# A change to a kernel

A Trainium2 kernel in Tile. Each change is traced through the code before it is run; then its result is given, and at the end why.

## The inputs

From the reference program:

~~~python
kernel_name = 'mk_xattn_ffn_d4_seqx_r8_c1eb67'
~~~

The reference program's inputs, by name, type and shape:

~~~text
x: float32 [4, 256, 256]
ctx_2048: float32 [4, 1601, 256]
pos_BxS2: int32 [4, 1601]
itok_BxS_4096_4607: int32 [4, 256]
L0_xattn_W_qkv: float32 [768, 256]
L0_xattn_W_o: float32 [256, 256]
L0_xattn_beta_q: float32 []
L0_xattn_beta_k: float32 []
L0_xattn_gate: float32 []
L0_xattn_log_tau: float32 []
L0_ffn_W1: float32 [8, 256, 512]
L0_ffn_b1: float32 [8, 512]
L0_ffn_W2: float32 [8, 512, 512]
L0_ffn_b2: float32 [8, 512]
L0_ffn_W3: float32 [8, 512, 256]
L0_ffn_b3: float32 [8, 256]
L0_ffn_Wg: float32 [256, 8]
L0_ffn_bg: float32 [8]
L1_xattn_Wq: float32 [2048, 256]
L1_xattn_Wk: float32 [512, 256]
L1_xattn_Wv: float32 [512, 256]
L1_xattn_Wo: float32 [256, 2048]
L1_xattn_q_norm_w: float32 [128]
L1_xattn_k_norm_w: float32 [128]
L1_ffn_weight: float32 [256, 256]
L1_ffn_scale_weight: float32 [256]
L1_ffn_bias: float32 [256]
L2_xattn_q_w: float32 [256, 256]
L2_xattn_q_b: float32 [256]
L2_xattn_k_w: float32 [256, 256]
L2_xattn_k_b: float32 [256]
L2_xattn_v_w: float32 [256, 256]
L2_xattn_v_b: float32 [256]
L2_xattn_k_img_w: float32 [256, 256]
L2_xattn_k_img_b: float32 [256]
L2_xattn_v_img_w: float32 [256, 256]
L2_xattn_v_img_b: float32 [256]
L2_xattn_o_w: float32 [256, 256]
L2_xattn_o_b: float32 [256]
L2_xattn_norm_q_w: float32 [256]
L2_xattn_norm_k_w: float32 [256]
L2_xattn_norm_k_img_w: float32 [256]
L2_ffn_Wg: float32 [256, 8]
L2_ffn_W1: float32 [8, 256, 352]
L2_ffn_W3: float32 [8, 256, 352]
L2_ffn_W2: float32 [8, 352, 256]
L2_ffn_sw1: float32 [256, 352]
L2_ffn_sw3: float32 [256, 352]
L2_ffn_sw2: float32 [352, 256]
L3_xattn_Wq: float32 [256, 2048]
L3_xattn_Wk: float32 [256, 512]
L3_xattn_Wv: float32 [256, 512]
L3_xattn_Wo: float32 [2048, 256]
L3_xattn_q_norm_w: float32 [128]
L3_xattn_k_norm_w: float32 [128]
L3_ffn_w_gate: float32 [256, 8]
L3_ffn_w_gate_up: float32 [8, 256, 256]
L3_ffn_w_down: float32 [8, 128, 256]
L3_ffn_w_sh_gate_up: float32 [256, 1024]
L3_ffn_w_sh_down: float32 [512, 256]
~~~

## The kernel

This version passes the check below. Parts that the changes do not touch are left out, as marked.

~~~python
# ... lines 1 to 5 stand in the diff
from concourse._compat import with_exitstack
from concourse.masks import make_identity, make_upper_triangular
F32 = mybir.dt.float32
I32 = mybir.dt.int32
AF = mybir.ActivationFunctionType
ALU = mybir.AluOpType
AX = mybir.AxisListType
P = 128
B = 4
S = 256
D = 256
NC_ = 2
NJ = B * S // P
NCTX = 1601
IMG = 257
TXT = NCTX - IMG
E = 8
TOPK0 = 54
KVH, GRP, HD = 4, 4, 128
NH2, HD2 = 16, 16
# ... lines 26 to 29 left out
CAP = B * S // E
H2C = [(0, 128), (128, 128), (256, 96)]
THETA = 10000.0
LOWEST = -3.4e38
MAGIC = 12582912.0
PI = math.pi
PI_IN = 3.1415925
PI2_A = 6.28125
PI2_B = 0.0019340515136718750
PI2_C = 2.0 * PI - PI2_A - PI2_B
def chunks(n):
    return [(o, min(P, n - o)) for o in range(0, n, P)]
@with_exitstack
def kernel_body(ctx: ExitStack, tc: tile.TileContext, A, out: bass.AP):
# ... lines 44 to 51 stand in the diff
    def ps_tr():
        return psA.tile([P, 512], F32, tag="tr", name="tr")
    def ps_acc():
# ... lines 55 to 62 stand in the diff
        turn[0] += 1
        if e == "v":
            nc.vector.tensor_copy(o, i)
        else:
            nc.scalar.copy(o, i)
    X = []
    for j in range(NJ):
        xj = pp.tile([P, D], F32, tag=f"x{j}", name=f"x{j}")
        nc.sync.dma_start(xj, A["x"][j * P : (j + 1) * P, :])
        X.append(xj)
    ident = pp.tile([P, P], F32, tag="ident", name="ident")
    make_identity(nc, ident)
    mhalf = pp.tile([P, E], F32, tag="mhalf", name="mhalf")
    nc.gpsimd.memset(mhalf, -0.5)
    revi = pp.tile([P, E], F32, tag="revi", name="revi")
    nc.gpsimd.iota(revi, [[-1, E]], base=E, channel_multiplier=0, allow_small_or_imprecise_dtypes=True)
    cst = pp.tile([P, 72], F32, tag="cst", name="cst")
    nc.sync.dma_start(cst, A["consts"])
    hmask, invf = cst[:, 0:8], cst[:, 8:72]
    def rsqrt(dst, src, mul, eps, n, k):
        t = small([P, E], "rsq_t")
        nc.vector.tensor_scalar(t[:n, :k], src, mul, eps, ALU.mult, ALU.add)
        nc.gpsimd.tensor_tensor(dst, t[:n, :k], mhalf[:n, :k], ALU.pow)
    def layernorm(nat=None):
        halves = []
        for hf in range(2):
            xt = pp.tile([P, NC_, 512], F32, tag="xlnT", name="xlnT", bufs=3)
            for pr in range(2):
                ps = ps_tr()
                pv = ps.rearrange("p (c t) -> p c t", c=NC_)
                for tt in range(2):
                    j = hf * 4 + pr * 2 + tt
                    st = small([P, 6], "bnst")
                    nc.vector.bn_stats(st, X[j])
                    mv = small([P, 2], "bnmv")
                    nc.vector.bn_aggr(mv, st)
                    rstd = small([P, 1], "rstd")
                    rsqrt(rstd, mv[:, 1:2], 1.0, 1e-5, P, 1)
                    xl = nat[j] if nat is not None else small([P, D], "xl", 2)
                    nc.vector.tensor_scalar(xl, X[j], mv[:, 0:1], rstd, ALU.subtract, ALU.mult)
                    for c in range(NC_):
                        nc.tensor.transpose(pv[:, c, tt * P : (tt + 1) * P], xl[:, c * P : (c + 1) * P], ident)
                evac(xt[:, :, pr * S : (pr + 1) * S], pv)
            halves.append(xt)
        return halves
# ... lines 108 to 114 stand in the diff
        nc.vector.tensor_tensor(X[j], ps, X[j], ALU.add)
    def bc(ap, n):
        return ap.unsqueeze(2).to_broadcast([P, NJ, n])
    def router(pool, xT, wg, bias=None):
        ps = ps_acc()
        pv = ps[:, 0 : NJ * E].rearrange("p (j e) -> p j e", e=E)
        for j in range(NJ):
            for c in range(NC_):
                nc.tensor.matmul(pv[:, j, :], xtok(xT, j, c), wg[:, c, :], start=(c == 0), stop=(c == NC_ - 1))
        lg = pool.tile([P, NJ, E], F32, tag="lg", name="lg")
        if bias is None:
            nc.vector.tensor_copy(lg, pv)
        else:
            nc.vector.tensor_tensor(lg, pv, bias.unsqueeze(1).to_broadcast([P, NJ, E]), ALU.add)
        mx = small([P, NJ], "rt_mx")
        nc.vector.tensor_reduce(mx, lg, AX.X, ALU.max)
        nc.vector.tensor_tensor(lg, lg, bc(mx, E), ALU.subtract)
        nc.scalar.activation(lg, lg, AF.Exp)
        s = small([P, NJ], "rt_s")
        nc.vector.tensor_reduce(s, lg, AX.X, ALU.add)
        nc.vector.reciprocal(s, s)
        pr = pool.tile([P, NJ, E], F32, tag="probs", name="probs")
        nc.vector.tensor_tensor(pr, lg, bc(s, E), ALU.mult)
        return pr
    def first_max(pool, p, tag):
        mx = small([P, NJ], tag + "_m")
        nc.vector.tensor_reduce(mx, p, AX.X, ALU.max)
        oh = pool.tile([P, NJ, E], F32, tag=tag, name=tag)
        nc.vector.tensor_tensor(oh, p, bc(mx, E), ALU.is_equal)
        nc.vector.tensor_tensor(oh, oh, revi.unsqueeze(1).to_broadcast([P, NJ, E]), ALU.mult)
        w = small([P, NJ], tag + "_w")
        nc.vector.tensor_reduce(w, oh, AX.X, ALU.max)
        nc.vector.tensor_tensor(oh, oh, bc(w, E), ALU.is_equal)
        return mx, oh
    def top2(pool, p):
        m1, o1 = first_max(pool, p, "oh1")
        rest = pool.tile([P, NJ, E], F32, tag="rest", name="rest")
        nc.vector.scalar_tensor_tensor(
            rest.rearrange("p j e -> p (j e)"), o1.rearrange("p j e -> p (j e)"), -2.0,
            p.rearrange("p j e -> p (j e)"), ALU.mult, ALU.add,
        )
        m2, o2 = first_max(pool, rest, "oh2")
        nc.vector.tensor_tensor(o1, o1, o2, ALU.add)
        nc.vector.tensor_tensor(o1, o1, p, ALU.mult)
        return m1, m2, o1
    def topk_attention(xT):
        with (
            tc.tile_pool(name="l0a", bufs=2) as pool,
            tc.tile_pool(name="l0a1", bufs=1) as one,
        ):
            w = wslot()
            nc.sync.dma_start(w[:, 0:1024], A["l0a_w"])
            wq = w[:, 0:512].rearrange("p (c o) -> p c o", c=NC_)
            wo = w[:, 512:1024].rearrange("p (c o) -> p c o", c=NC_)
            sc4 = one.tile([P, 4], F32, tag="sc4", name="sc4")
            nc.sync.dma_start(sc4, A["l0a_s"].partition_broadcast(P))
# ... lines 171 to 173 left out
            nc.scalar.activation(al, sc4[:, 0:1], AF.Exp, scale=-1.0)
            nc.scalar.activation(tau, sc4[:, 1:2], AF.Exp)
            nc.vector.tensor_scalar_add(al, al, 1.0)
            nc.vector.reciprocal(al, al)
            nc.vector.tensor_scalar(coef, al, -1.0, 1.0, ALU.mult, ALU.add)
            nc.vector.tensor_tensor(coef, coef, sc4[:, 3:4], ALU.mult)
            nc.vector.tensor_tensor(al, al, sc4[:, 2:3], ALU.mult)
            nc.vector.tensor_tensor(coef, coef, al, ALU.add)
            nc.vector.tensor_scalar(coef, coef, D**-0.5, tau, ALU.mult, ALU.mult)
            ch = chunks(NCTX)
            for b in range(B):
                ctxT = load_ctxT(b)
# ... lines 186 to 191 left out
                QT = pool.tile([P, NC_, S], F32, tag="QT", name="QT")
# ... lines 193 to 202 left out
                PT = pool.tile([P, len(ch), S], F32, tag="PT", name="PT")
                rs = []
                for tt in range(2):
                    sc = pool.tile([P, NCTX], F32, tag="sc", name="sc")
                    for o in range(0, NCTX, 1024):
                        wd = min(1024, NCTX - o)
                        st = ps_sc()
# ... lines 210 to 220 left out
                    src = sc
                    for r in range(rounds):
                        nc.vector.max(m8[:, r, :], src)
                        if r < rounds - 1:
                            nc.vector.match_replace(work, m8[:, r, :], src, LOWEST)
                            src = work
                    last = TOPK0 - 1
                    thr = m8[:, last // 8, last % 8 : last % 8 + 1]
                    nm = small([P, 1], "nm")
# ... lines 230 to 256 left out
    def transpose_rows(src, ch, dst, engines):
        for c0 in range(0, len(ch), 4):
            group = ch[c0 : c0 + 4]
            ps = ps_tr()
            pv = ps.rearrange("p (c t) -> p c t", c=4)
            for i, (o, n) in enumerate(group):
                nc.tensor.transpose(pv[:n, i, :], src[:, o : o + n], ident)
            full = sum(n == P for _, n in group)
            if full:
                evac(dst(c0, c0 + full, P), pv[:, 0:full, :], engines)
            if full < len(group):
                n = group[-1][1]
                evac(dst(c0 + full, c0 + full + 1, n), pv[:n, full : full + 1, :], engines)
    def dense_moe(xT):
        with (
            tc.tile_pool(name="l0f", bufs=2) as pool,
            tc.tile_pool(name="l0f1", bufs=1) as one,
        ):
# ... lines 275 to 283 left out
            _, _, comb = top2(one, probs)
# ... lines 285 to 312 left out
    def gqa(xT, key, rope):
        ch = chunks(NCTX + (S if rope else 0))
        nk, nch = ch[-1][0] + ch[-1][1], len(ch)
        lead = S // P if rope else 0
        with (
            tc.tile_pool(name=key, bufs=2) as pool,
            tc.tile_pool(name=key + "1", bufs=1) as one,
        ):
# ... lines 321 to 326 left out
            wo = wos.rearrange("p (h o) -> p h o", h=KVH * GRP)
            nw = one.tile([P, 2, HD], F32, tag="nw", name="nw")
# ... lines 329 to 332 left out
            state = {}
# ... lines 334 to 359 left out
            def heads(src, n, m, wn, tab):
                sq = pool.tile([P, 4, HD], F32, tag="sq", name="sq")
                nc.scalar.activation(sq[:n, :m, :], src, AF.Square)
                ss = small([P, 4], "ss")
                nc.vector.tensor_reduce(ss[:n, :m], sq[:n, :m, :], AX.X, ALU.add)
                rs = small([P, 4], "rs")
                rsqrt(rs[:n, :m], ss[:n, :m], 1.0 / HD, 1e-6, n, m)
                nx = pool.tile([P, 4, HD], F32, tag="nx", name="nx")
                for i in range(m):
                    nc.vector.scalar_tensor_tensor(
                        nx[:n, i, :], src[:, i, :], rs[:n, i : i + 1], wn[:n, :], ALU.mult, ALU.mult
                    )
                if not rope:
                    return nx
                cos, sin = tab
                t2 = pool.tile([P, 4, HD], F32, tag="sq", name="t2")
                for half in range(2):
                    nc.gpsimd.tensor_tensor(
                        t2[:n, :m, half * 64 : half * 64 + 64], nx[:n, :m, 64 - half * 64 : 128 - half * 64],
                        sin, ALU.mult,
                    )
                for half, op in ((0, ALU.subtract), (1, ALU.add)):
                    hs = slice(half * 64, half * 64 + 64)
                    nc.vector.tensor_tensor(nx[:n, :m, hs], nx[:n, :m, hs], cos, ALU.mult)
                    nc.vector.tensor_tensor(nx[:n, :m, hs], nx[:n, :m, hs], t2[:n, :m, hs], op)
                return nx
            def produce(u):
# ... lines 387 to 391 left out
                ctxT = state["ctxT"]
                KT = pool.tile([P, nk], F32, tag="KT", name="KT")
                V = pool.tile([P, nch, HD], F32, tag="V", name="V")
                QT = pool.tile([P, 2, GRP * P], F32, tag="QT", name="QT")
                state[u] = (KT, V, QT)
                for c0 in range(0, nch, 2):
# ... lines 398 to 403 left out
                    for i, (o, _) in enumerate(group):
                        for c in range(NC_):
                            if c0 + i < lead:
                                lhs = xtok(xT, b * 2 + c0 + i, c)
                            else:
                                lhs = ctxT[:, c, o - lead * P : o - lead * P + n]
# ... lines 410 to 416 left out
                    tr = ps_tr()
# ... lines 418 to 421 left out
                for tt in range(2):
# ... lines 423 to 435 left out
                    tr = ps_tr()
# ... lines 437 to 439 left out
            def scores(u, tt, g):
                KT, _, QT = state[u]
                mx = small([P, 2], "mx")
                tiles = []
                for s, o in enumerate(range(0, nk, 1024)):
                    wd = min(1024, nk - o)
                    st = ps_sc()
                    for k in range(0, wd, 512):
                        n = min(512, wd - k)
                        nc.tensor.matmul(
                            st[:, k // 512, :n], QT[:, tt, g * P : (g + 1) * P], KT[:, o + k : o + k + n],
                            start=True, stop=True,
                        )
                    flat = st.rearrange("p a b -> p (a b)")[:, :wd]
                    nc.vector.tensor_reduce(mx[:, s : s + 1], flat, AX.X, ALU.max)
                    tiles.append((o, wd, flat))
                nm = small([P, 1], "nm")
                nc.vector.tensor_reduce(nm, mx, AX.X, ALU.max, negate=True)
                pe = pool.tile([P, nk], F32, tag="pe", name="pe")
                sums = small([P, 2], "sums")
                for s, (o, wd, flat) in enumerate(tiles):
                    nc.scalar.activation(
                        pe[:, o : o + wd], flat, AF.Exp, bias=nm, accum_out=sums[:, s : s + 1]
                    )
                rz = small([P, 1], "rz")
                nc.vector.tensor_reduce(rz, sums, AX.X, ALU.add)
                nc.vector.reciprocal(rz, rz)
                nc.gpsimd.tensor_scalar(pe, pe, rz, 1.0, ALU.mult, ALU.mult)
                return pe
            def finish(u, tt, g, pe):
                b, kv = divmod(u, KVH)
                _, V, _ = state[u]
                if g == 0:
                    state["PT"] = one.tile([P, nch, GRP * P], F32, tag="PT", name="PT")
                PT = state["PT"]
                transpose_rows(pe, ch, lambda c0, c1, n: PT[:n, c0:c1, g * P : (g + 1) * P], "aav")
                if g < GRP - 1:
                    return
                ps = ps_acc()
                for k, (o, n) in enumerate(ch):
                    nc.tensor.matmul(ps, V[:n, k, :], PT[:n, k, :], start=(k == 0), stop=(k == nch - 1))
                OT = pool.tile([P, GRP * P], F32, tag="OT", name="OT")
                evac(OT, ps)
                ps = ps_acc()
                for i in range(GRP):
                    nc.tensor.matmul(
                        ps[:, :D], OT[:, i * P : (i + 1) * P], wo[:, kv * GRP + i, :],
                        start=(i == 0), stop=(i == GRP - 1),
                    )
                residual(b * 2 + tt, ps[:, :D])
            units = B * KVH
            for _ in produce(0):
                pass
            steps = [(u, tt, g) for u in range(units) for tt in range(2) for g in range(GRP)]
            ahead = iter(())
            pe = scores(*steps[0])
            for i, step in enumerate(steps):
                if i % 8 == 0:
                    ahead = produce(step[0] + 1) if step[0] + 1 < units else iter(())
                next(ahead, None)
                if i % 8 == 7:
                    for _ in ahead:
                        pass
                nxt = scores(*steps[i + 1]) if i + 1 < len(steps) else None
                if i % 8 < 5:
                    next(ahead, None)
                finish(*step, pe)
                pe = nxt
                if step[1:] == (1, GRP - 1):
                    del state[step[0]]
    def linear(xT):
        with tc.tile_pool(name="l1f", bufs=1) as one:
            w = wslot()
            nc.sync.dma_start(w[:, 0:512], A["l1f_w"])
            wt = w[:, 0:512].rearrange("p (c o) -> p c o", c=NC_)
            sb = one.tile([P, 2, D], F32, tag="sb", name="sb")
            nc.sync.dma_start(sb, A["l1f_sb"].partition_broadcast(P))
            ws = one.tile([P, NC_, D], F32, tag="ws", name="ws")
            nc.vector.tensor_tensor(ws, wt, sb[:, 0, :].unsqueeze(1).to_broadcast([P, NC_, D]), ALU.mult)
            for j in range(NJ):
                ps = ps_acc()
                for c in range(NC_):
                    nc.tensor.matmul(ps[:, :D], xtok(xT, j, c), ws[:, c, :], start=(c == 0), stop=(c == NC_ - 1))
                nc.gpsimd.tensor_tensor(X[j], X[j], sb[:, 1, :], ALU.add)
                residual(j, ps[:, :D])
    def image_text(xT):
        ch = chunks(NCTX)
# ... lines 527 to 565 stand in the diff
                    parts = [[(0, n, wtx)], [(0, half, wtx), (half, n, wim)], [(0, n, wim)]][kind]
                    for lo, hi, wt in parts:
# ... lines 568 to 670 stand in the diff
        gv = g[:n, :wd]
        if len(dst.shape) == 3:
            gv = gv.rearrange("p (c t) -> p c t", c=dst.shape[1])
        nc.scalar.activation(gv, psg, AF.Silu)
        nc.vector.tensor_tensor(dst, psu, gv, ALU.mult)
    def capacity_moe(xT, nat):
        with (
            tc.tile_pool(name="l2f", bufs=2) as pool,
            tc.tile_pool(name="l2f1", bufs=1) as one,
        ):
            wg = one.tile([P, NC_, E], F32, tag="wg", name="wg")
            nc.sync.dma_start(wg, A["l2f_wg"])
            shw = wslot()
            nc.sync.dma_start(shw[:, 0:2176], A["l2f_sw"])
# ... lines 685 to 695 left out
            nc.gpsimd.iota(slot, [[1, CAP]], base=0, channel_multiplier=0, allow_small_or_imprecise_dtypes=True)
            probs = router(one, xT, wg)
            gate, oh = first_max(one, probs, "oh1")
            ps = ps_acc()
            pv = ps[:, 0 : NJ * E].rearrange("p (j e) -> p j e", e=E)
            for j in range(NJ):
                for i in range(j + 1):
                    nc.tensor.matmul(pv[:, j, :], tri if i == j else ones, oh[:, i, :], start=(i == 0), stop=(i == j))
            place = one.tile([P, NJ, E], F32, tag="place", name="place")
            nc.vector.tensor_tensor(place, pv, oh, ALU.mult)
            nc.vector.tensor_scalar_add(place, place, -1.0)
            seat = one.tile([P, NJ, E, CAP], F32, tag="seat", name="seat")
            for j in range(NJ):
                nc.vector.tensor_tensor(
                    seat[:, j], slot.unsqueeze(1).to_broadcast([P, E, CAP]),
                    place[:, j, :].unsqueeze(2).to_broadcast([P, E, CAP]), ALU.is_equal,
                )
            xd = one.tile([P, NC_, E * CAP], F32, tag="xd", name="xd")
            for c in range(NC_):
                for k in range(2):
                    ps = ps_acc()
                    for j in range(NJ):
                        nc.tensor.matmul(
                            ps, nat[j][:, c * P : (c + 1) * P],
                            seat[:, j, k * 4 : (k + 1) * 4, :].rearrange("p e s -> p (e s)"),
                            start=(j == 0), stop=(j == NJ - 1),
                        )
                    evac(xd[:, c, k * 512 : (k + 1) * 512], ps)
            oe = one.tile([P, E, D], F32, tag="oe", name="oe")
            for e in range(E):
                w = wslot()
                nc.sync.dma_start(w[:, 0:2176], A["l2f_w"][e])
                w1, w3, w2 = views(w)
                hT = pool.tile([P, 3, CAP], F32, tag="hT", name="hT")
                pg, pu = ps_acc(), ps_acc()
                for ps, wt in ((pg, w1), (pu, w3)):
                    for hc, (o, n) in enumerate(H2C):
# ... lines 733 to 737 left out
                gated(pool, hT[:, 0:2, :], pg[:, 0:S].rearrange("p (c t) -> p c t", c=2),
                      pu[:, 0:S].rearrange("p (c t) -> p c t", c=2))
# ... lines 740 to 745 left out
            s1, s3, s2 = views(shw)
            for hf in range(2):
# ... lines 748 to 756 left out
                for t in range(4):
                    ps = ps_tr()
                    for hc, (o, n) in enumerate(H2C):
# ... lines 760 to 762 left out
                    residual(hf * 4 + t, ps[:, :D])
            for j in range(NJ):
                sT = pool.tile([P, E, P], F32, tag="sT", name="sT")
                for k in range(2):
                    tr = ps_tr()
                    for i in range(4):
                        nc.tensor.transpose(tr[:, i * P : (i + 1) * P], seat[:, j, k * 4 + i, :], ident)
                    evac(sT[:, k * 4 : (k + 1) * 4, :].rearrange("p e t -> p (e t)"), tr)
                ps = ps_acc()
                for e in range(E):
                    nc.tensor.matmul(ps[:, :D], sT[:, e, :], oe[:, e, :], start=(e == 0), stop=(e == E - 1))
                nc.vector.scalar_tensor_tensor(X[j], ps[:, :D], gate[:, j : j + 1], X[j], ALU.mult, ALU.add)
    def shared_moe(xT):
        with (
            tc.tile_pool(name="l3f", bufs=2) as pool,
            tc.tile_pool(name="l3f1", bufs=1) as one,
        ):
            wg = one.tile([P, NC_, E], F32, tag="wg", name="wg")
            nc.sync.dma_start(wg, A["l3f_wg"])
            ws = []
            for k in range(2):
                w = wslot()
                nc.sync.dma_start(w[:, 0:3072].rearrange("p (e f) -> p e f", e=4), A["l3f_w"][:, k * 4 : (k + 1) * 4, :])
                ws += [w[:, i * 768 : (i + 1) * 768] for i in range(4)]
            shw = wslot()
            nc.sync.dma_start(shw[:, 0:3072], A["l3f_sw"])
            probs = router(one, xT, wg)
            m1, m2, comb = top2(one, probs)
            nc.vector.tensor_tensor(m1, m1, m2, ALU.add)
            nc.vector.reciprocal(m1, m1)
            nc.vector.tensor_tensor(comb, comb, bc(m1, E), ALU.mult)
            parts = []
            for e in range(E):
                gu = ws[e][:, 0:512].rearrange("p (c f) -> p c f", c=2)
                parts.append(([(gu[:, :, 0:I3], gu[:, :, I3:])], [ws[e][:, 512:768]], e))
            sgu = shw[:, 0:2048].rearrange("p (c f) -> p c f", c=2)
            parts.append((
# ... lines 800 to 803 left out
            for gus, downs, e in parts:
                for hf in range(2):
                    acts = pool.tile([P, len(gus), 512], F32, tag=f"act{len(gus)}", name="acts")
                    for i, (wgt, wup) in enumerate(gus):
                        pg, pu = ps_acc(), ps_acc()
                        for ps, wt in ((pg, wgt), (pu, wup)):
                            for c in range(NC_):
                                nc.tensor.matmul(ps, wt[:, c, :], xT[hf][:, c, :], start=(c == 0), stop=(c == NC_ - 1))
                        gated(pool, acts[:, i, :], pg, pu)
                    for t in range(4):
                        j = hf * 4 + t
                        ps = ps_tr()
                        for i, wd in enumerate(downs):
                            nc.tensor.matmul(
                                ps[:, :D], acts[:, i, t * P : (t + 1) * P], wd, start=(i == 0), stop=(i == len(downs) - 1)
                            )
                        if e is None:
                            residual(j, ps[:, :D])
                            nc.sync.dma_start(out[j * P : (j + 1) * P, :], X[j])
                        else:
# ... lines 824 to 839 stand in the diff
    if c * P != k:
        w = np.concatenate([w, np.zeros((c * P - k, n), w.dtype)])
    return w.reshape(c, P, n).transpose(1, 0, 2).reshape(P, c * n)
def _layout(np, a):
    cat = np.concatenate
    r = {"x": a["x"].reshape(B * S, D)}
    ctx = a["ctx_2048"]
    ctx = cat([ctx[:, IMG:], ctx[:, :IMG]], 1)
    r["ctx"] = ctx
    r["ctxT"] = ctx.reshape(B, NCTX, NC_, P).transpose(0, 3, 2, 1)
    pos = a["pos_BxS2"]
    pos = cat([a["itok_BxS_4096_4607"], pos[:, IMG:], pos[:, :IMG]], 1)
    n = -(-pos.shape[1] // P) * P
    pos = cat([pos, np.zeros((B, n - pos.shape[1]), pos.dtype)], 1)
    r["pos"] = pos.reshape(B, n // P, P).transpose(0, 2, 1)
    cst = np.zeros((P, 72), np.float32)
    cst[np.arange(P), np.arange(P) // HD2] = HD2**-0.5
# ... lines 857 to 867 left out
    for key, name in (("l1a", "L1_xattn_"), ("l3a", "L3_xattn_")):
        g = lambda k: a[name + k]
        wq, wk, wv, wo = (g(k).T if key == "l1a" else g(k) for k in ("Wq", "Wk", "Wv", "Wo"))
# ... lines 871 to 873 left out
        r[key + "_wo"] = _fold(np, wo)
# ... lines 875 to 878 left out
    both = lambda p: cat([g(p[0]).T, g(p[1]).T], 1)
    r["l2a_w"] = cat(
# ... lines 881 to 883 left out
    r["l2a_kvp"] = np.stack(
# ... lines 885 to 896 left out
def kernel(**inputs):
    import numpy as _np
    import concourse.bacc as _bacc
    import concourse.tile as _tile
    from concourse.bass_utils import run_bass_kernel_spmd as _run
    nc = _bacc.Bacc("TRN2", target_bir_lowering=False, num_devices=1)
    arrays, args = {}, {}
    for name, v in _layout(_np, {k: _np.asarray(v) for k, v in inputs.items()}).items():
        arrays[f"in_{name}"] = v
        args[name] = nc.dram_tensor(f"in_{name}", v.shape, mybir.dt.from_np(v.dtype), kind="ExternalInput").ap()
    out = nc.dram_tensor("out_0", (B * S, D), F32, kind="ExternalOutput").ap()
# ... lines 908 to 911 left out
~~~

## The check

Each version is built for the chip and then run in the instruction-level simulator with its race detector on. The run must end, and the outputs must be finite and agree with the reference within bounds. A version can fail by a data race, a semaphore race, a deadlock, NaN or inf, wrong values, a read of memory that it has not written, or a refusal by the build. The simulator fills memory that was never written with NaN and refuses most reads of bytes that still belong to an earlier tile. Tile gives a tile its slot at its first write; tiles of one tag take their slots in the order in which the code first writes them, while other ready work may be reordered; a deadlock over slots is found when the kernel is built.

## Change 1, to the kernel above

~~~diff
--- before.py
+++ after.py
@@ -1,5 +1,5 @@
 import math
-from contextlib import ExitStack
+from contextlib import ExitStack, contextmanager
 import concourse.bass as bass
 import concourse.tile as tile
 from concourse import mybir
@@ -44,8 +44,6 @@
     nc = tc.nc
     pp = ctx.enter_context(tc.tile_pool(name="persist", bufs=1))
     sm = ctx.enter_context(tc.tile_pool(name="small", bufs=4))
-    wring = ctx.enter_context(tc.tile_pool(name="wring", bufs=3))
-    cpool = ctx.enter_context(tc.tile_pool(name="cpool", bufs=1))
     psA = ctx.enter_context(tc.tile_pool(name="psA", bufs=2, space=bass.MemoryType.PSUM))
     def ps_sc():
         return psA.tile([P, 2, 512], F32, tag="sc", name="sc")
@@ -55,8 +53,13 @@
         return psA.tile([P, 512], F32, tag="acc", name="acc")
     def small(shape, tag, bufs=4):
         return sm.tile(shape, F32, tag=tag, name=tag, bufs=bufs)
+    pools = {}
+    @contextmanager
+    def rings(n):
+        with tc.tile_pool(name="wring", bufs=n) as pools["w"], tc.tile_pool(name="cpool", bufs=1) as pools["c"]:
+            yield
     def wslot():
-        return wring.tile([P, 4096], F32, tag="w", name="w")
+        return pools["w"].tile([P, 4096], F32, tag="w", name="w")
     turn = [0]
     def evac(o, i, engines="av"):
         e = engines[turn[0] % len(engines)]
@@ -108,7 +111,7 @@
     def xtok(xT, j, c):
         return xT[j // 4][:, c, (j % 4) * P : (j % 4 + 1) * P]
     def load_ctxT(b):
-        t = cpool.tile([P, NC_, NCTX], F32, tag="ctxT", name="ctxT")
+        t = pools["c"].tile([P, NC_, NCTX], F32, tag="ctxT", name="ctxT")
         nc.sync.dma_start(t, A["ctxT"][b])
         return t
     def residual(j, ps):
@@ -527,39 +530,68 @@
         nch = len(ch)
         mixed = TXT // P
         half = TXT - mixed * P
+        G4 = NH2 // 4
+        VW = HD2 + 1
+        SEGS = [(0, 512), (512, 512), (1024, TXT - 1024), (TXT, IMG)]
+        quads = [ch[i : i + 4] for i in range(0, nch, 4)]
         with (
             tc.tile_pool(name="l2a", bufs=2) as pool,
             tc.tile_pool(name="l2a1", bufs=1) as one,
         ):
-            w = wslot()
-            nc.sync.dma_start(w[:, 0:3072], A["l2a_w"])
+            w = one.tile([P, 3072], F32, tag="w", name="w")
+            nc.sync.dma_start(w, A["l2a_w"])
             wtx = w[:, 0:1024].rearrange("p (c o) -> p c o", c=NC_)
             wim = w[:, 1024:2048].rearrange("p (c o) -> p c o", c=NC_)
             wq = w[:, 2048:2560].rearrange("p (c o) -> p c o", c=NC_)
             wo = w[:, 2560:3072].rearrange("p (c o) -> p c o", c=NC_)
-            kvp = one.tile([P, 3, 3 * D], F32, tag="kvp", name="kvp")
+            nwk = one.tile([P, 3, D], F32, tag="nwk", name="nwk")
             for kind, lo, hi in ((0, 0, P), (1, 0, half), (1, half, P), (2, 0, P)):
-                src = A["l2a_kvp"][1 if kind == 2 or lo else 0]
-                nc.sync.dma_start(kvp[lo:hi, kind, :], src.partition_broadcast(hi - lo))
+                src = A["l2a_kvp"][1 if kind == 2 or lo else 0, 2 * D :]
+                nc.sync.dma_start(nwk[lo:hi, kind, :], src.partition_broadcast(hi - lo))
+            kvb = one.tile([2, 2 * D], F32, tag="kvb", name="kvb")
+            nc.sync.dma_start(kvb, A["l2a_kvp"][:, 0 : 2 * D])
+            flags = one.tile([2, 3, P], F32, tag="flags", name="flags")
+            for kind, lo, hi, k in ((0, 0, P, 0), (1, 0, half, 0), (1, half, P, 1), (2, 0, P, 1)):
+                nc.gpsimd.iota(
+                    flags[:, kind, lo:hi], [[0, hi - lo]], base=1 - k, channel_multiplier=2 * k - 1,
+                    allow_small_or_imprecise_dtypes=True,
+                )
             qp = one.tile([P, 3, D], F32, tag="qp", name="qp")
             nc.sync.dma_start(qp, A["l2a_qp"].partition_broadcast(P))
+            nc.vector.tensor_scalar_mul(qp[:, 1, :], qp[:, 1, :], HD2**-0.5)
+            kpads = []
+            for i, kind in enumerate((0, 0, 1, 2)):
+                t = one.tile([P, NH2, 32], F32, tag=f"kpad{i}", name=f"kpad{i}")
+                nc.gpsimd.memset(t, 0.0)
+                for lo, hi, k in [[(0, P, 0)], [(0, half, 0), (half, P, 1)], [(0, P, 1)]][kind]:
+                    nc.gpsimd.memset(t[lo:hi, :, HD2 + k : HD2 + k + 1], 1.0)
+                kpads.append(t)
+            qpads, vbufs = [], []
+            for i in range(2):
+                t = one.tile([P, 2, NH2, 32], F32, tag=f"qpad{i}", name=f"qpad{i}")
+                nc.gpsimd.memset(t, 0.0)
+                qpads.append(t)
+                t = one.tile([P, nch + 1, NH2 * VW + 16], F32, tag=f"vbuf{i}", name=f"vbuf{i}")
+                nc.gpsimd.memset(t, 1.0)
+                nc.gpsimd.memset(t[half:, mixed, :], 0.0)
+                nc.gpsimd.memset(t[:half, nch, :], 0.0)
+                vbufs.append(t)
             state = {}
-            def norm(src, n, bias, nw):
-                kb = pool.tile([P, D], F32, tag="kb", name="kb")
-                nc.vector.tensor_tensor(kb[:n], src, bias, ALU.add)
+            def rms(src, n):
                 sq = pool.tile([P, D], F32, tag="sq", name="sq")
                 ss = small([P, 1], "ss1")
-                nc.scalar.activation(sq[:n], kb[:n], AF.Square, accum_out=ss[:n])
+                nc.scalar.activation(sq[:n], src, AF.Square, accum_out=ss[:n])
                 rs = small([P, 1], "rs1")
                 rsqrt(rs[:n], ss[:n], 1.0 / D, 1e-6, n, 1)
-                nc.vector.scalar_tensor_tensor(kb[:n], kb[:n], rs[:n], nw, ALU.mult, ALU.mult)
-                return kb
+                return rs
+            def heads(ap):
+                return ap.rearrange("p (h d) -> p h d", h=NH2)
             def produce(b):
                 ctxT = load_ctxT(b)
-                KT = pool.tile([P, NC_, NCTX], F32, tag="KT", name="KT")
-                V = pool.tile([P, nch, D], F32, tag="V", name="V")
-                QT = []
-                state[b] = (KT, V, QT)
+                KT = pool.tile([P, G4, NCTX], F32, tag="KT", name="KT")
+                V, Q = vbufs[b % 2], qpads[b % 2]
+                QT = pool.tile([P, G4, S], F32, tag="QT0", name="QT0")
+                state[b] = (KT, V, Q, QT)
                 for k, (o, n) in enumerate(ch):
                     kind = (k >= mixed) + (k > mixed)
                     ps = ps_acc()
@@ -568,103 +600,159 @@
                         for c in range(NC_):
                             nc.tensor.matmul(
                                 ps[lo:hi, :], ctxT[:, c, o + lo : o + hi], wt[:, c, :],
-                                start=(c == 0), stop=(c == NC_ - 1),
+                                start=(c == 0), stop=False, skip_group_check=True,
                             )
-                    nc.vector.tensor_tensor(V[:n, k, :], ps[:n, D : 2 * D], kvp[:n, kind, D : 2 * D], ALU.add)
-                    kn = norm(ps[:n, 0:D], n, kvp[:n, kind, 0:D], kvp[:n, kind, 2 * D :])
+                    nc.tensor.matmul(ps[:n, :], flags[:, kind, :n], kvb, start=False, stop=True, skip_group_check=True)
+                    rs = rms(ps[:n, 0:D], n)
+                    kp = kpads[k % 2 if kind == 0 else kind + 1]
+                    nc.vector.scalar_tensor_tensor(
+                        kp[:n, :, 0:HD2], heads(ps[:n, 0:D]), rs[:n], heads(nwk[:n, kind, :]), ALU.mult, ALU.mult
+                    )
+                    for lo, hi, at in [[(0, n, k)], [(0, half, k), (half, n, nch)], [(0, n, k)]][kind]:
+                        vk = V[lo:hi, at, 0 : NH2 * VW].rearrange("p (h d) -> p h d", h=NH2)
+                        nc.scalar.copy(vk[:, :, 0:HD2], heads(ps[lo:hi, D : 2 * D]))
                     yield
-                    tr = ps_tr()
-                    tv = tr[:, 0:S].rearrange("p (c t) -> p c t", c=NC_)
-                    for c in range(NC_):
-                        nc.tensor.transpose(tv[:, c, :n], kn[:n, c * P : (c + 1) * P], ident[:n, :n])
-                    evac(KT[:, :, o : o + n], tv[:, :, :n])
+                    tr = ps_acc().rearrange("p (g t) -> p g t", g=G4)
+                    for g in range(G4):
+                        nc.tensor.transpose(
+                            tr[:, g, :n], kp[:n, g * 4 : g * 4 + 4, :].rearrange("p h d -> p (h d)"), ident[:n, :n]
+                        )
+                    evac(KT[:, :, o : o + n], tr[:, :, :n], "aav")
                 for tt in range(2):
                     ps = ps_acc()
                     for c in range(NC_):
                         nc.tensor.matmul(
                             ps[:, :D], xtok(xT, b * 2 + tt, c), wq[:, c, :], start=(c == 0), stop=(c == NC_ - 1)
                         )
-                    qn = norm(ps[:, :D], P, qp[:, 0, :], qp[:, 1, :])
+                    kb = pool.tile([P, D], F32, tag="kb", name="kb")
+                    nc.vector.tensor_tensor(kb, ps[:, :D], qp[:, 0, :], ALU.add)
+                    rs = rms(kb, P)
+                    nc.vector.memset(Q[:, tt, :, HD2 : HD2 + 2], 0.0)
+                    nc.vector.scalar_tensor_tensor(
+                        Q[:, tt, :, 0:HD2], heads(kb), rs, heads(qp[:, 1, :]), ALU.mult, ALU.mult
+                    )
                     yield
-                    tr = ps_tr()
-                    tv = tr[:, 0:S].rearrange("p (c t) -> p c t", c=NC_)
+                    tr = ps_acc().rearrange("p (g t) -> p g t", g=G4)
+                    for g in range(G4):
+                        nc.tensor.transpose(
+                            tr[:, g, :], Q[:, tt, g * 4 : g * 4 + 4, :].rearrange("p h d -> p (h d)"), ident
+                        )
+                    evac(QT[:, :, tt * P : (tt + 1) * P], tr)
+            def maxima(b, g):
+                KT, _, Q, QT = state[b]
+                for tt in range(2):
+                    mx = small([P, 4, 3], "mx3")
+                    for s, (o, n) in enumerate(SEGS):
+                        for j in range(4):
+                            ps = ps_tr()
+                            r = slice(32 * j, 32 * j + 32)
+                            nc.tensor.matmul(
+                                ps[:, :n], QT[r, g, tt * P : (tt + 1) * P], KT[r, g, o : o + n], start=True, stop=True
+                            )
+                            if s < 3:
+                                nc.vector.tensor_reduce(mx[:, j, s : s + 1], ps[:, :n], AX.X, ALU.max)
+                            else:
+                                nc.vector.tensor_reduce(
+                                    Q[:, tt, g * 4 + j, HD2 + 1 : HD2 + 2], ps[:, :n], AX.X, ALU.max, negate=True
+                                )
+                        yield
+                    nc.vector.tensor_reduce(
+                        Q[:, tt, g * 4 : g * 4 + 4, HD2], mx, AX.X, ALU.max, negate=True
+                    )
+            def attend(b, g):
+                KT, V, Q, _ = state[b]
+                tr = ps_acc()
+                for tt in range(2):
+                    nc.tensor.transpose(
+                        tr[:, tt * P : (tt + 1) * P], Q[:, tt, g * 4 : g * 4 + 4, :].rearrange("p h d -> p (h d)"), ident
+                    )
+                QT = pool.tile([P, S], F32, tag="QT1", name="QT1")
+                evac(QT, tr[:, 0:S], "a")
+                acc = ps_acc().rearrange("p (k t) -> p k t", k=2)
+                if g == 0:
+                    state["ob"] = pool.tile([P, 2, D], F32, tag="ob", name="ob")
+                ob = state["ob"]
+                waiting = None
+                began = set()
+                def values(quad, i0, pts):
+                    for i, (o, n) in enumerate(quad):
+                        k = i0 + i
+                        kind = (k >= mixed) + (k > mixed)
+                        for a, at in [[(0, k)], [(0, k), (1, nch)], [(1, k)]][kind]:
+                            for j in range(4):
+                                h = g * 4 + j
+                                nc.tensor.matmul(
+                                    acc[32 * j : 32 * j + 32, a, :], V[:n, at, h * VW : h * VW + 32], pts[j][:n, i, :],
+                                    start=(j not in began), stop=(k == nch - 1), skip_group_check=True,
+                                )
+                                began.add(j)
+                for qi, quad in enumerate(quads):
+                    m, n = len(quad), quad[0][1]
+                    pts = []
+                    for j in range(4):
+                        st = ps_sc().rearrange("p a (b t) -> p (a b) t", b=2)
+                        r = slice(32 * j, 32 * j + 32)
+                        for i, (o, n) in enumerate(quad):
+                            nc.tensor.matmul(st[:n, i, :], KT[r, g, o : o + n], QT[r, :], start=True, stop=True)
+                        pt = pool.tile([P, 4, S], F32, tag="pt", name="pt", bufs=6)
+                        nc.scalar.activation(pt[:n, :m, :], st[:n, :m, :], AF.Exp)
+                        pts.append(pt)
+                        yield
+                    if waiting is not None:
+                        values(*waiting)
+                    waiting = (quad, qi * 4, pts)
+                values(*waiting)
+                oS = pool.tile([P, 512], F32, tag="oS", name="oS")
+                nc.scalar.copy(oS, acc.rearrange("p k t -> p (k t)"))
+                tr = ps_acc()
+                for i in range(4):
+                    nc.tensor.transpose(tr[:, i * P : (i + 1) * P], oS[:, i * P : (i + 1) * P], ident)
+                tv = tr.rearrange("p (k t h d) -> p k t h d", k=2, t=2, h=4)
+                r = small([P, 2, 2, 4], "rz")
+                t1 = pool.tile([P, 2, 2, 4, HD2], F32, tag="t1", name="t1")
+                for k in range(2):
+                    nc.vector.reciprocal(r[:, k], tv[:, k, :, :, HD2])
+                for k in range(2):
+                    nc.vector.tensor_tensor(
+                        t1[:, k], tv[:, k, :, :, 0:HD2], r[:, k].unsqueeze(3).to_broadcast([P, 2, 4, HD2]), ALU.mult
+                    )
+                nc.vector.tensor_tensor(
+                    ob[:, :, g * 64 : (g + 1) * 64].rearrange("p t (h d) -> p t h d", h=4), t1[:, 0], t1[:, 1], ALU.add
+                )
+                if g < G4 - 1:
+                    return
+                for tt in range(2):
+                    j = b * 2 + tt
+                    tr = ps_acc()
                     for c in range(NC_):
-                        nc.tensor.transpose(tv[:, c, :], qn[:, c * P : (c + 1) * P], ident)
-                    QT.append(pool.tile([P, 8, NC_, P], F32, tag="QT", name="QT", bufs=3))
-                    for i in range(8):
-                        dst, mk = QT[tt][:, i], hmask[:, i : i + 1]
-                        if i % 2:
-                            nc.vector.tensor_scalar_mul(dst, tv, mk)
-                        else:
-                            nc.scalar.activation(dst, tv, AF.Copy, scale=mk)
-            def scores(b, tt, h):
-                KT, _, QT = state[b]
-                c = h // 8
-                lhs = QT[tt][:, h % 8, c, :]
-                s0, s1 = ps_sc(), ps_sc()
-                rest = TXT - 1024
-                segs = [(s0[:, 0, :], 0, 512), (s0[:, 1, :], 512, 512), (s1[:, 0, :], 1024, rest), (s1[:, 1, :], TXT, IMG)]
-                for dst, o, n in segs:
-                    nc.tensor.matmul(dst[:, :n], lhs, KT[:, c, o : o + n], start=True, stop=True)
-                flat = s0.rearrange("p a b -> p (a b)")
-                mx = small([P, 2], "mx")
-                nm = small([P, 2], "nm2")
-                nc.vector.tensor_reduce(mx[:, 0:1], flat, AX.X, ALU.max)
-                nc.vector.tensor_reduce(mx[:, 1:2], s1[:, 0, :rest], AX.X, ALU.max)
-                nc.vector.tensor_reduce(nm[:, 1:2], s1[:, 1, :IMG], AX.X, ALU.max, negate=True)
-                nc.vector.tensor_reduce(nm[:, 0:1], mx, AX.X, ALU.max, negate=True)
-                pe = pool.tile([P, NCTX], F32, tag="pe", name="pe")
-                sums = small([P, 3], "sums3")
-                nc.scalar.activation(pe[:, 0:1024], flat, AF.Exp, bias=nm[:, 0:1], accum_out=sums[:, 0:1])
-                nc.scalar.activation(pe[:, 1024:TXT], s1[:, 0, :rest], AF.Exp, bias=nm[:, 0:1], accum_out=sums[:, 2:3])
-                nc.scalar.activation(pe[:, TXT:], s1[:, 1, :IMG], AF.Exp, bias=nm[:, 1:2], accum_out=sums[:, 1:2])
-                rz = small([P, 2], "rz2")
-                nc.vector.tensor_tensor(sums[:, 0:1], sums[:, 0:1], sums[:, 2:3], ALU.add)
-                nc.vector.reciprocal(rz, sums[:, 0:2])
-                nc.gpsimd.tensor_scalar(pe[:, 0:TXT], pe[:, 0:TXT], rz[:, 0:1], 1.0, ALU.mult, ALU.mult)
-                nc.gpsimd.tensor_scalar(pe[:, TXT:], pe[:, TXT:], rz[:, 1:2], 1.0, ALU.mult, ALU.mult)
-                return pe
-            def finish(b, tt, h, pe):
-                _, V, _ = state[b]
-                if h == 0:
-                    state["acc"] = ps_acc()
-                acc = state["acc"]
-                PT = pool.tile([P, nch, P], F32, tag="PT", name="PT")
-                transpose_rows(pe, ch, lambda c0, c1, n: PT[:n, c0:c1, :], "av")
-                hs = slice(h * HD2, (h + 1) * HD2)
-                for k, (o, n) in enumerate(ch):
-                    nc.tensor.matmul(acc[:, hs], PT[:n, k, :], V[:n, k, hs], start=(k == 0), stop=(k == nch - 1))
-                if h < NH2 - 1:
-                    return
-                j = b * 2 + tt
-                ob = pool.tile([P, D], F32, tag="kb", name="ob")
-                nc.scalar.copy(ob, acc[:, :D])
-                tr = ps_tr()
-                for c in range(NC_):
-                    nc.tensor.transpose(tr[:, c * P : (c + 1) * P], ob[:, c * P : (c + 1) * P], ident)
-                oT = pool.tile([P, NC_, P], F32, tag="oT", name="oT")
-                evac(oT.rearrange("p c t -> p (c t)"), tr[:, 0:S])
-                ps = ps_acc()
-                for c in range(NC_):
-                    nc.tensor.matmul(ps[:, :D], oT[:, c, :], wo[:, c, :], start=(c == 0), stop=(c == NC_ - 1))
-                nc.gpsimd.tensor_tensor(X[j], X[j], qp[:, 2, :], ALU.add)
-                residual(j, ps[:, :D])
+                        nc.tensor.transpose(tr[:, c * P : (c + 1) * P], ob[:, tt, c * P : (c + 1) * P], ident)
+                    oT = pool.tile([P, NC_, P], F32, tag="oT", name="oT")
+                    evac(oT.rearrange("p c t -> p (c t)"), tr[:, 0:S], "a")
+                    ps = ps_acc()
+                    for c in range(NC_):
+                        nc.tensor.matmul(ps[:, :D], oT[:, c, :], wo[:, c, :], start=(c == 0), stop=(c == NC_ - 1))
+                    nc.gpsimd.tensor_tensor(X[j], X[j], qp[:, 2, :], ALU.add)
+                    residual(j, ps[:, :D])
             for _ in produce(0):
                 pass
-            steps = [(b, tt, h) for b in range(B) for tt in range(2) for h in range(NH2)]
+            slots = [(b, g) for b in range(B) for g in range(G4)]
+            for _ in maxima(*slots[0]):
+                pass
             ahead = iter(())
-            pe = scores(*steps[0])
-            for i, step in enumerate(steps):
-                if i % 32 == 0:
-                    ahead = produce(step[0] + 1) if step[0] + 1 < B else iter(())
-                if i % 2 == 0:
-                    next(ahead, None)
-                if i % 32 == 31:
+            for i, (b, g) in enumerate(slots):
+                if g == 0:
+                    ahead = produce(b + 1) if b + 1 < B else iter(())
+                nxt = maxima(*slots[i + 1]) if i + 1 < len(slots) else iter(())
+                if g == G4 - 1:
                     for _ in ahead:
                         pass
-                nxt = scores(*steps[i + 1]) if i + 1 < len(steps) else None
-                finish(*step, pe)
-                pe = nxt
+                for n, _ in enumerate(attend(b, g)):
+                    if n % 2 == 0:
+                        next(nxt, None)
+                    if n % 3 == 0:
+                        next(ahead, None)
+                for _ in nxt:
+                    pass
     def gated(pool, dst, psg, psu):
         g = pool.tile([P, 512], F32, tag="gate", name="gate")
         n, wd = dst.shape[0], math.prod(dst.shape[1:])
@@ -824,16 +912,19 @@
                             nc.vector.scalar_tensor_tensor(
                                 X[j], ps[:, :D], comb[:, j, e : e + 1], X[j], ALU.mult, ALU.add
                             )
-    topk_attention(layernorm())
-    dense_moe(layernorm())
-    gqa(layernorm(), "l1a", rope=True)
-    linear(layernorm())
-    image_text(layernorm())
-    with tc.tile_pool(name="nat", bufs=1) as natp:
-        nat = [natp.tile([P, D], F32, tag=f"nat{j}", name=f"nat{j}") for j in range(NJ)]
-        capacity_moe(layernorm(nat), nat)
-    gqa(layernorm(), "l3a", rope=False)
-    shared_moe(layernorm())
+    with rings(3):
+        topk_attention(layernorm())
+        dense_moe(layernorm())
+        gqa(layernorm(), "l1a", rope=True)
+        linear(layernorm())
+    with tc.tile_pool(name="cpool", bufs=1) as pools["c"]:
+        image_text(layernorm())
+    with rings(3):
+        with tc.tile_pool(name="nat", bufs=1) as natp:
+            nat = [natp.tile([P, D], F32, tag=f"nat{j}", name=f"nat{j}") for j in range(NJ)]
+            capacity_moe(layernorm(nat), nat)
+        gqa(layernorm(), "l3a", rope=False)
+        shared_moe(layernorm())
 def _fold(np, w):
     k, n = w.shape
     c = -(-k // P)
~~~

### Trace

1. Hunks in order.
   - Imports: `contextmanager` added.
   - Pools: fixed `wring`/`cpool` become `pools["w"]`/`pools["c"]`, opened by `rings(n)` or a plain `with`. `wslot` and `load_ctxT` follow.
   - `image_text` setup: own `w` of 3072 columns, `nwk`, `kvb`, `flags`, four `kpad`, two `qpad`, two `vbuf`.
   - `produce`: bias enters by a K=2 matmul. K and Q are padded to 32 channels per head. `KT` is [P,4,1601].
   - New `maxima` on tag `tr`. New `attend` on tags `sc`, `acc`, `pt`, `oS`, `t1`.
   - Driver loop, then the calls at the bottom under new pool scopes.

2. Names and scopes. `wslot` runs only inside the two `rings(3)` blocks. `image_text` does not call it, and its `load_ctxT` finds `pools["c"]` from the plain `with`. Each `layernorm()` argument draws on `pp`, `sm` and `psA`, which stay open. No key is read before it is set.

3. Numbers: TXT = 1344, mixed = 10, half = 64, nch = 13, last chunk 65 rows, quads of 4, 4, 4, 1. SEGS cover 0..1344 and 1344..1601. Partition starts are 0 and 64, or 32j.

4. Bias matmul. For k=0, `base=1, channel_multiplier=-1` gives partitions 0 and 1 the values 1, 0; for k=1 it gives 0, 1. So `flags.T @ kvb` selects row 0 or row 1 of the K and V biases. In the mixed chunk `ps[0:64]` starts in quadrants 0 and 1, and `ps[64:128]` in quadrants 2 and 3. Each clears only its own quadrants, so the closing `start=False` matmul adds everywhere. For n=65 it writes the same 65 partitions. The K=2 matmul uses rows that overlap the K=128 ones, so it is not a disjoint row tile beside them. Values agree with the old `kvp` add.

5. Padding. `kpads` has kinds 0,0,1,2, and `k % 2 if kind == 0 else kind + 1` picks 0/1, 2, 3. Channel 16 is 1 on text rows and channel 17 on image rows; the rest stay zero. `Q` channels 16:18 are zeroed before the transpose into `QT0`, so `maxima` sees raw scores. It then writes the negated image max to channel 17 and the negated text max to channel 16. `attend` transposes `Q` again, so each score comes out minus its own segment's max. The scale HD2**-0.5, formerly in `hmask`, now sits in `qp[:, 1, :]`. Could a zeroing meet an older reader? `Q` alternates by `b % 2`, and `produce(b+2)` is emitted after `attend(b, 3)`; the tracked WAR holds it.

6. V and sums. VW = 17; the widest read is 15·17+32 = 287 of 288 columns, and `memset(t, 1.0)` fills all of them. Column 16 of each head stays 1 and gives the sum. For k=10, rows 64.. of slot 10 and rows ..64 of slot 13 are zero, so both full-K matmuls add only their own segment. No unwritten byte is read.

7. Accumulator. At k=0 each j starts once in quadrant j, clearing bits for that bank and quadrant. Do the image columns (a=1), never given a start, pick up old data? Their bits were cleared by that same start, so at k=10 they are overwritten, then added to at k=11, 12. The Trainium skill's PSUM page states exactly this rule: only the first matmul issued there clears, and disjoint columns are safe. All 512 columns in all quadrants are written before `nc.scalar.copy(oS, ...)`.

8. Row tiles. Score matmuls use K=32 at 32j. The Trainium skill's TensorE page permits starts 0/32/64/96, and by its PSUM page different row tiles of one tiling mode must not write one bank and quadrant at once. In `attend` each j has its own `st`; in `maxima` each j has its own `ps_tr`. A slot's reuse waits for its ACT or DVE reader. `values` uses column tiles, allowed within one bank. For j=3 the start of 96 with 32 rows stays within the page's limits.

9. `pt` has 6 slots, yet quad 1 writes pts 4..7 before `values(*waiting)` reads pts 0..3 in the code. Eight would be live in program order. Does pt6 wait for ever? It needs pt0's readers, the quad-0 `values` matmuls. Those depend on pts 0..3, V and `acc`, not on pt6. PE work ahead of them includes `st6` and `st7`, whose slots free after the pt4 and pt5 activations. The matmuls are not first writes of tag `pt`, so as ready work they can be placed before pt6's activation. Middle trip, quad 2: pts 4..7 await their values while pts 8, 9 take the slots freed from pts 2 and 3; values of quad 1 are again ready once pt7 is written. Last, quad 3: the same.

10. Does tag `acc` close a cycle? `acc` is first written in `values` of quad 0. Produce tiles written earlier are consumed by Square, the K multiply, the V copy, the query's bias add and evacuations, none needing `pt`; every `yield` in `produce` comes after the last read of its `ps`. While `acc` holds one bank, the rest pass through the other, and the final `tr = ps_acc()` follows the copy out of `acc`. `KT(b+1)` needs only `attend(b-1)` finished. The cycle does not form.

11. SBUF bytes.
   - `one`: 12288+3072+2048+1536+3072+8192+8192+32256 = 70656.
   - `pool`: sq 2048, KT 51232, QT0 8192, kb 2048, pt 24576, QT1 2048, ob 4096, oS 4096, t1 2048, oT 2048 = 102432.
   - ctxT 12808. Persistent 8192+512+64+288+12288 = 21344.
   - `small`: `xl` 2048; seventeen visible tags of 32 B × 4, or 2176; `rz` and `mx3` at 64 B × 4, or 512; 4736 in all.
   - Sum 211976; rounding KT and ctxT to 32 bytes makes 212032, against about 212,800. About 800 bytes remain. Small tags in the left-out `topk_attention` lines cannot be counted, so this stays a risk, not a finding.

12. Output. Transpose i of `oS` holds (k, t) = divmod(i, 2), and the view `(k t h d)` of 2·2·4·32 = 512 matches. `tv[..., HD2]` is a sum holding exp of about 0, hence nonzero. Each vector op has at most one PSUM input. Text and image results are added as before. `attend` yields 16, 16, 16 and 4 per its quads of four heads, so 16 in all; `maxima` is drained afterwards, and `ahead` before g=3, so `state[b+1]` exists when `maxima(b+1, 0)` runs.

13. Correction to step 12: four quads of four heads give 16 yields in total. Even n gives 8 maxima steps, and n % 3 gives 6 produce steps per group; both tails are drained, so nothing is skipped.

14. Weighing. No certain fault appears. The riskiest new access is pt6 over pt0, closed by `values(*waiting)`, whose operands are ready without pt6. The narrow space total is the next risk, with a build refusal as its failure. The forecast is a pass.

Verdict before the run: it passes the check (chance of passing: 73 in 100).

### Result

The version passed the check. It also gave the right result on a Trainium2 chip.

## Why change 1 passed

A near version failed with a data race:

~~~text
PsumBankConflict: PSUM bank conflict (core 0): PE WRITE(acc_14014) and the earlier PE WRITE(acc_14014) both use PSUM bank 2, partitions 0-31, and nothing orders them: the earlier instruction is PE instruction #5307 and engine PE is only synchronized with PE instructions through #5299. PSUM collision: two Tensor Engine matmuls from different row tiles (stationary operands at SBUF partitions 0 and 64, tiling mode 64x32) write the same PSUM bank quadrant (partitions 0-31 and 0-31) without ordering. The PE array runs different row tiles of one tiling mode concurrently; on trn2 this is NRT error 1004 (PSUM_COLLISION) at 4 or more fp32 columns per matmul and silently wrong sums at 1-2 columns.
[cut]
~~~

From that version to this one:

~~~diff
--- before.py
+++ after.py
@@ -572,6 +572,8 @@
                 nc.gpsimd.memset(t, 0.0)
                 qpads.append(t)
-                t = one.tile([P, nch, NH2 * VW + 16], F32, tag=f"vbuf{i}", name=f"vbuf{i}")
+                t = one.tile([P, nch + 1, NH2 * VW + 16], F32, tag=f"vbuf{i}", name=f"vbuf{i}")
                 nc.gpsimd.memset(t, 1.0)
+                nc.gpsimd.memset(t[half:, mixed, :], 0.0)
+                nc.gpsimd.memset(t[:half, nch, :], 0.0)
                 vbufs.append(t)
             state = {}
@@ -607,6 +609,7 @@
                         kp[:n, :, 0:HD2], heads(ps[:n, 0:D]), rs[:n], heads(nwk[:n, kind, :]), ALU.mult, ALU.mult
                     )
-                    vk = V[:n, k, 0 : NH2 * VW].rearrange("p (h d) -> p h d", h=NH2)
-                    nc.scalar.copy(vk[:, :, 0:HD2], heads(ps[:n, D : 2 * D]))
+                    for lo, hi, at in [[(0, n, k)], [(0, half, k), (half, n, nch)], [(0, n, k)]][kind]:
+                        vk = V[lo:hi, at, 0 : NH2 * VW].rearrange("p (h d) -> p h d", h=NH2)
+                        nc.scalar.copy(vk[:, :, 0:HD2], heads(ps[lo:hi, D : 2 * D]))
                     yield
                     tr = ps_acc().rearrange("p (g t) -> p g t", g=G4)
@@ -676,11 +679,10 @@
                         k = i0 + i
                         kind = (k >= mixed) + (k > mixed)
-                        for lo, hi, a in [[(0, n, 0)], [(0, half, 0), (half, n, 1)], [(0, n, 1)]][kind]:
+                        for a, at in [[(0, k)], [(0, k), (1, nch)], [(1, k)]][kind]:
                             for j in range(4):
                                 h = g * 4 + j
                                 nc.tensor.matmul(
-                                    acc[32 * j : 32 * j + 32, a, :], V[lo:hi, k, h * VW : h * VW + 32], pts[j][lo:hi, i, :],
+                                    acc[32 * j : 32 * j + 32, a, :], V[:n, at, h * VW : h * VW + 32], pts[j][:n, i, :],
                                     start=(j not in began), stop=(k == nch - 1), skip_group_check=True,
-                                    tile_position=(lo, 32 * j),
                                 )
                                 began.add(j)
~~~

The easiest place to break was chunk k=10 in `values`, where 64 text rows and 64 image rows both add into `acc`. Each head j writes one 32-partition quadrant of one bank, with text and image in different columns.

The near version cut the operands with `V[lo:hi, k, ...]` and `tile_position=(lo, 32 * j)`, giving row tiles at 0 and 64. Its message names exactly those partitions, mode 64x32, two PE writes of `acc` and partitions 0-31, so j=0. It does not give the k, but only the mixed chunk has lo=64.

The deciding rule is in the message and on the PSUM skill page: different row tiles of one tiling mode may not write one bank and quadrant unordered, and disjoint columns do not help.

This version reads `V[:n, at, ...]` against `pts[j][:n, i, :]`, so both matmuls start at partition 0 and use all 128 rows. `memset(t[half:, mixed, :], 0.0)` and `memset(t[:half, nch, :], 0.0)` zero the foreign rows, including the ones in column 16 that form the sums. The split copy puts image rows into slot `nch`, so neither zero block is overwritten.

The trace in hindsight. Steps 6 to 8 decided it: full-K reads, zeroed halves, one clear per quadrant, and only column tiles, no second row tile, in `values`. Step 8 did not spell out that a split at row 64 would have collided there, though step 6 had the full-K fact.

Step 12 is false in "attend yields 16, 16, 16 and 4 per its quads": each of the four quads yields 4, in total 16, as step 13 corrected.

Step 11's total recounts to 212032 of about 212,800 bytes. It rested on left-out small tags; the passing build settles that doubt. It also settles the slot doubts over `pt` in step 9 and `acc` in step 10.

To carry over. When a matmul into a shared PSUM accumulator covers part of the contraction rows, check whether its operands start in another row tile than a neighbour writing the same bank and quadrant. If full rows with zero padding replace the split, check that every foreign row, sum columns included, is zero and stays so.
